# Reworked last-quad epilogue: finishing work shared among Vector, Scalar and Pool, with regrouped final stores and reordered Pool loop

A Trainium2 kernel in raw Bass, reviewed for correctness before it was run.

## The reference

~~~python
import numpy as np
import jax
import jax.numpy as jnp
def _softmax(x, axis=-1):
    return jax.nn.softmax(x, axis=axis)
def _gelu(x):
    return jax.nn.gelu(x, approximate=True)
def _silu(x):
    return jax.nn.silu(x)
def _sigmoid(x):
    return jax.nn.sigmoid(x)
def _layernorm(x, axis=-1, eps=1e-05):
    m = jnp.mean(x, axis=axis, keepdims=True)
    v = jnp.var(x, axis=axis, keepdims=True)
    return (x - m) / jnp.sqrt(v + eps)
def _scatter_add(tgt, idx, src, axis=0):
    return tgt.at[idx].add(src)
def _segment_sum(src, seg, n):
    return jax.ops.segment_sum(src, seg, n)
kernel_name = 'mk_adj_resnorm_d1_adj_r2_b0c785'
def setup_inputs(seed: int=0):
    np.random.seed(seed)
    _w = jnp.asarray
    def _rec_inputs():
        import jax
        import jax.numpy as jnp
        _gk = jax.random.key(seed)
        x = -0.0005207 + 1.001 * jax.random.normal(jax.random.fold_in(_gk, 1), (4096, 128), jnp.float32)
        _a = jax.random.bernoulli(jax.random.fold_in(_gk, 2), 0.00390625, (4096, 4096))
        _a = jnp.logical_or(_a, jnp.swapaxes(_a, -1, -2))
        _a = jnp.logical_or(_a, jnp.eye(4096, dtype=bool))
        adj = _a.astype(jnp.int32)
        return (x, adj)
    x, adj = _rec_inputs()
    def _L0_gnn_setup():
        import jax, jax.numpy as jnp
        import numpy as np
        N = 4096
        IN_CH = 128
        HID = 128
        NEG_INF = -1000000000.0
        key = jax.random.key(seed)
        ks = jax.random.split(key, 7)
        inlayer = jax.random.normal(ks[0], (N, IN_CH), dtype=jnp.float32)
        adj_mat = jax.random.randint(ks[1], (N, N), 0, 2, dtype=jnp.int32)
        s0 = (6.0 / (IN_CH + HID)) ** 0.5
        s1 = (6.0 / (HID + 1)) ** 0.5
        W = jax.random.uniform(ks[2], (HID, IN_CH), jnp.float32, -s0, s0)
        w1 = jax.random.uniform(ks[3], (1, HID), jnp.float32, -s1, s1)
        b1 = jax.random.uniform(ks[4], (1,), jnp.float32, -s1, s1)
        w2 = jax.random.uniform(ks[5], (1, HID), jnp.float32, -s1, s1)
        b2 = jax.random.uniform(ks[6], (1,), jnp.float32, -s1, s1)
        return {'inlayer': inlayer, 'adj_mat': adj_mat, 'W': W, 'w1': w1, 'b1': b1, 'w2': w2, 'b2': b2}
    _L0_gnn_all = _L0_gnn_setup()
    _L0_gnn_in = {k: v for k, v in _L0_gnn_all.items() if k in ('W', 'w1', 'b1', 'w2', 'b2')}
    del _L0_gnn_all
    return {'x': x, 'adj': adj, 'L0_gnn_W': _L0_gnn_in['W'], 'L0_gnn_w1': _L0_gnn_in['w1'], 'L0_gnn_b1': _L0_gnn_in['b1'], 'L0_gnn_w2': _L0_gnn_in['w2'], 'L0_gnn_b2': _L0_gnn_in['b2']}
def reference(x, adj, L0_gnn_W, L0_gnn_w1, L0_gnn_b1, L0_gnn_w2, L0_gnn_b2):
    import jax
    import jax.numpy as jnp
    def _L0_gnn_ref(inlayer, adj_mat, W, w1, b1, w2, b2):
        import jax, jax.numpy as jnp
        import numpy as np
        N = 4096
        IN_CH = 128
        HID = 128
        NEG_INF = -1000000000.0
        in_fts = W @ inlayer.T
        f1 = (w1 @ in_fts).T + b1
        f2 = (w2 @ in_fts).T + b2
        logits = f1 + f2.T
        bias_mat = jnp.where(adj_mat > 0, 0.0, NEG_INF).astype(logits.dtype)
        coefs = jax.nn.softmax(jax.nn.leaky_relu(logits) + bias_mat, axis=-1)
        vals = coefs @ inlayer
        return vals
    x = _layernorm(x + _L0_gnn_ref(x, adj, L0_gnn_W, L0_gnn_w1, L0_gnn_b1, L0_gnn_w2, L0_gnn_b2), axis=-1)
    return x
_drawn_inputs = setup_inputs
def setup_inputs(seed=0):
    import zlib
    import numpy as np
    out = dict(_drawn_inputs(seed))
    spreads = {}
    factors = {}
    for name, (base, spread) in spreads.items():
        noise = np.random.default_rng([zlib.crc32(name.encode()), seed]).standard_normal(out[name].shape)
        drawn = base * np.exp(spread * noise) if base else spread * noise
        out[name] = jnp.asarray(drawn.astype(out[name].dtype))
    for name, factor in factors.items():
        out[name] = (out[name] * factor).astype(out[name].dtype)
    return out
~~~

## The kernel before

This version passed the check below.

Parts that the change does not touch are left out, as marked.

~~~python
from contextlib import ExitStack
import concourse.bass as bass
from concourse import mybir
ALU = mybir.AluOpType
ACT = mybir.ActivationFunctionType
F32 = mybir.dt.float32
F16 = mybir.dt.float16
BF16 = mybir.dt.bfloat16
FP8 = mybir.dt.float8e5
I32 = mybir.dt.int32
U32 = mybir.dt.uint32
I8 = mybir.dt.int8
AX_X = mybir.AxisListType.X
P = 128
SQ = 32
NEG_SLOPE = 0.01
NEG_INF = 1.0e9
EPS = 1.0e-5
SCALE = 64.0
LOW = 2048.0
TINY = 2.0 ** -60
F2_SPAN = 13.8
F_ABS = 31.0
X_MAX = 510.0
X_MIN = 0.25
EDGE = -68.0
MINUS = 0x3C3C3C3C
PLUS = 0x80808080
def gat_kernel(nc, x, adj, W, w1, b1, w2, b2, out):
    N, D = x.shape
    NT = N // P
    QT = 4
    NQ = NT // QT
    A = P // SQ
    JA = N // A
    NK = JA // SQ
    KB = 4
    NB = NK // KB
    G = P // SQ
    DV = D + 1
    BCH = 4
    CN = NK // BCH
    NXB = NK // KB
    TB = G * JA
# ... lines 45 to 49 left out
    with ExitStack() as ctx:
        def sb(name, shape, dt):
            return ctx.enter_context(nc.sbuf_tensor(name, shape, dt))
        def sem(name):
            return ctx.enter_context(nc.semaphore(name))
# ... lines 55 to 101 left out
        gsum = sb("gsum", [P, NT], F32)
        mrow = sb("mrow", [P, NT], F32)
        ea = sb("ea", [P, 2, NT], F32)
        ac = sb("ac", [P, 2, NT], F32)
        xt8 = sb("xt8", [P, NB], F32)
        xt1 = sb("xt1", [P, 1], F32)
        xeps = sb("xeps", [P, DV], F32)
        ntot = sb("ntot", [P, QT, DV], F32)
        rec = sb("rec", [P, QT], F32)
        bns = sb("bns", [P, 2, QT, 6], F32)
        mv = sb("mv", [P, 2, QT, 2], F32)
        vpe = sb("vpe", [P, QT], F32)
        mhalf = sb("mhalf", [P, QT], F32)
        rstd = sb("rstd", [P, 2, QT], F32)
        nmr = sb("nmr", [P, 2, QT], F32)
        own = sb("own", [P, 3, QT], F32)
        rec_l, vpe_l, rstd_l = (own[:, i] for i in range(3))
        gnmax = sb("gnmax", [P, 1], F32)
        gden = sb("gden", [P, 1], F32)
        ps = ctx.enter_context(nc.psum_tensor("ps", [P, 8, 512], F32))
        STAT_BANK = (3, 7)
        FIRST = 3
        w_in = sem("w_in")
        w12_in = sem("w12_in")
        b12_in = sem("b12_in")
        xl_in = [sem(f"xl_in{i}") for i in range(BCH)]
        xn_in = sem("xn_in")
        nat_in = [sem(f"nat_in{i}") for i in range(QT)]
        ident_zero = sem("ident_zero")
        same_step = sem("same_step")
        consts_ready = sem("consts_ready")
        pick_ready = sem("pick_ready")
# ... lines 134 to 163 left out
        rows_ready = sem("rows_ready")
        row_step = sem("row_step")
        ea_ready = sem("ea_ready")
        y_act = sem("y_act")
        y_ready = [sem(f"y_ready{m}") for m in range(2)]
        hi_ready = [sem(f"hi_ready{m}") for m in range(2)]
        table_ready = [sem(f"table_ready{m}") for m in range(2)]
        xt1_ready = sem("xt1_ready")
        xsum_made = sem("xsum_made")
        xeps_ready = sem("xeps_ready")
        sign_ready = sem("sign_ready")
        cast_done = sem("cast_done")
        comb_done = sem("comb_done")
        turn_done = sem("turn_done")
        plus_ready = sem("plus_ready")
        sums_made = sem("sums_made")
        sums_out = sem("sums_out")
        sums_added = sem("sums_added")
        low_lifted = sem("low_lifted")
        total_ready = sem("total_ready")
        rec_ready = sem("rec_ready")
        y_done = sem("y_done")
        bn_step = sem("bn_step")
        mv_ready = sem("mv_ready")
        pool_step = sem("pool_step")
        rstd_ready = sem("rstd_ready")
        out_ready = sem("out_ready")
        last_step = sem("last_step")
        last_var_ready = sem("last_var_ready")
        last_rstd_ready = sem("last_rstd_ready")
        last_ready = sem("last_ready")
        last_stored = sem("last_stored")
        out_stored = [sem(f"out_stored{i}") for i in range(2)]
        flag_ready = sem("flag_ready")
        g_adj_in = sem("g_adj_in")
        g_f2_made = sem("g_f2_made")
        g_f2_ready = sem("g_f2_ready")
        g_step = sem("g_step")
        g_max_ready = sem("g_max_ready")
        g_exp_ready = sem("g_exp_ready")
        g_turned = sem("g_turned")
        g_pt_ready = sem("g_pt_ready")
        g_sum_made = sem("g_sum_made")
        g_out_ready = sem("g_out_ready")
        g_rstd = sem("g_rstd")
        g_stored = sem("g_stored")
        steps_begun = {e.engine: sem(f"steps_begun_{n}") for n, e in
# ... lines 211 to 216 left out
        EARLY = 4
        AHEAD = 3
        block = ctx.enter_context(nc.Block())
        def fast(eng):
            eng.wait_ge(flag_ready, 1)
            return eng.value_load(flag[0:1, 0:1], min_val=0, max_val=1)
        def apart(eng):
            eng.sem_inc(steps_begun[eng.engine], 1)
        def load_x(eng, a, h):
            bs = slice(h * NB // BCH, (h + 1) * NB // BCH)
            eng.dma_start(xl[a * SQ:(a + 1) * SQ, :].rearrange("r (b n) -> r b n", b=NB)[:, bs],
                          x_cols[a][:, bs]).then_inc(xl_in[h], 16)
        def load_part(eng, t, c, a):
            dst = nat[a * SQ:(a + 1) * SQ, c, :].rearrange("s (g c) -> s g c", g=G)
            eng.dma_start(dst, adj_v[t, a]).then_inc(nat_in[c], 16)
        @block.sync
        def _(sp):
            def load_near(t, c):
                for a in range(A // 2):
                    load_part(sp, t, c, a)
            def load_tile(q, c):
                sp.wait_ge(cast_done, QT * q + c - QT + 1)
                apart(sp)
                load_near(QT * q + c, c)
            sp.dma_start(wsb[0:P // 2, :], W[0:P // 2, :]).then_inc(w_in, 16)
            for a in range(A // 2):
                load_x(sp, a, 0)
            for h in range(1, BCH):
                for a in range(A // 2):
                    load_x(sp, a, h)
            for t in range(QT):
                load_near(t, t)
            for c in range(AHEAD):
                load_tile(1, c)
            go = fast(sp)
            with sp.If(go):
                def load_quad(q, first=0):
                    for c in range(first, QT):
                        load_tile(q, c)
                load_quad(1, first=AHEAD)
                load_quad(2)
                load_quad(3)
                with sp.Fori(2, NQ // 2) as turn:
                    load_quad(2 * turn)
                    load_quad(2 * turn + 1)
                sp.wait_ge(out_ready, NQ - 1)
                for g in range(G):
                    sp.dma_start(out_g[NQ - 2, g], ybt[g * SQ:(g + 1) * SQ, 0]).then_inc(last_stored, 16)
                for c in range(QT):
                    sp.wait_ge(last_ready, c + 1)
                    for g in range(G):
                        sp.dma_start(out_g[NQ - 1, g][:, c],
                                     post[g * SQ:(g + 1) * SQ, 1, 0, c, 0:D]).then_inc(last_stored, 16)
                sp.wait_ge(out_stored[0], 16 * G * (NQ // 2 - 1))
                sp.wait_ge(out_stored[1], 16 * G * (NQ // 2 - 1))
                sp.wait_ge(last_stored, 16 * G * (QT + 1))
            with sp.Else():
                for c in range(QT):
                    sp.wait_ge(nat_in[c], 16 * A * (2 if c < AHEAD else 1))
                sp.wait_ge(cast_done, EARLY)
                with sp.Fori(0, NQ) as q:
                    for c in range(QT):
                        for g in range(G):
                            sp.dma_start(nat[g * SQ:(g + 1) * SQ, 0, :], adj_g[QT * q + c, g]).then_inc(g_adj_in, 16)
                        sp.wait_ge(g_out_ready, QT * q + c + 1)
                        apart(sp)
                        for g in range(G):
                            sp.dma_start(out_g[q, g][:, c],
                                         ybt[g * SQ:(g + 1) * SQ, 1, 0, :]).then_inc(g_stored, 16)
                        sp.wait_ge(g_stored, 16 * G * (QT * q + c + 1))
                        apart(sp)
            sp.nop()
        @block.gpsimd
        def _(pool):
# ... lines 291 to 303 left out
            pool.affine_select(out=same[:, :], in_=same[:, :], compare_op=ALU.is_ge, fill=0.0, base=0,
                               pattern=[[-SQ, A], [0, SQ]], channel_multiplier=1).then_inc(same_step, 1)
            pool.wait_ge(same_step, 2)
            pool.affine_select(out=same[:, :], in_=same[:, :], compare_op=ALU.is_ge, fill=0.0, base=SQ - 1,
                               pattern=[[SQ, A], [0, SQ]], channel_multiplier=-1).then_inc(consts_ready, 1)
            pool.wait_ge(f1_made, 2)
            pool.wait_ge(cast_done, 3)
            for g in range(G):
                pool.dma_start(xn[g * SQ:(g + 1) * SQ, :, :], x_g[g]).then_inc(xn_in, 16)
            pool.wait_ge(f1n_ready, G)
            pool.wait_ge(gst_ready, 2)
            pool.tensor_scalar(gsum[:, :], f1n[:, :], gst[:, 0:1], None, ALU.add).then_inc(row_step, 1)
            pool.tensor_scalar(ea[:, 1, :], f1n[:, :], NEG_SLOPE, None, ALU.mult).then_inc(row_step, 1)
            pool.wait_ge(row_step, 2)
            pool.tensor_scalar(mrow[:, :], gsum[:, :], 0.0, NEG_SLOPE, ALU.min, ALU.mult).then_inc(row_step, 1)
            pool.tensor_scalar(ea[:, 0, :], gsum[:, :], 0.0, None, ALU.max).then_inc(row_step, 1)
            pool.wait_ge(row_step, 4)
            pool.tensor_tensor(mrow[:, :], mrow[:, :], ea[:, 0, :], ALU.add).then_inc(row_step, 1)
            pool.wait_ge(row_step, 5)
            pool.tensor_tensor(ea[:, 0, :], gsum[:, :], mrow[:, :], ALU.subtract)
            pool.tensor_tensor(ea[:, 1, :], ea[:, 1, :], mrow[:, :], ALU.subtract).then_inc(ea_ready, 1)
            pool.tensor_tensor(rng[:, 0:1], gst[:, 0:1], gst[:, 1:2], ALU.add).then_inc(rng_step, 1)
            pool.tensor_scalar(rng[:, 1:2], gst[:, 0:1], gst[:, 1:2], None, ALU.max).then_inc(rng_step, 1)
            pool.wait_ge(rng_step, 2)
            pool.tensor_tensor(rng[:, 1:2], rng[:, 1:2], gst[:, 2:3], ALU.add).then_inc(rng_step, 1)
            pool.tensor_scalar(rng[:, 0:1], rng[:, 0:1], F2_SPAN, None, ALU.is_le).then_inc(rng_step, 1)
            pool.tensor_scalar(rng[:, 2:3], gst[:, 3:4], X_MAX ** 2, None, ALU.is_le).then_inc(rng_step, 1)
            pool.tensor_scalar(rng[:, 3:4], gst[:, 3:4], X_MIN ** 2 * NK * D, None, ALU.is_ge).then_inc(rng_step, 1)
            pool.wait_ge(rng_step, 6)
            pool.tensor_scalar(rng[:, 1:2], rng[:, 1:2], F_ABS, None, ALU.is_le).then_inc(rng_step, 1)
            pool.tensor_tensor(rng[:, 2:3], rng[:, 2:3], rng[:, 3:4], ALU.mult).then_inc(rng_step, 1)
            pool.wait_ge(rng_step, 8)
            pool.tensor_tensor(rng[:, 0:1], rng[:, 0:1], rng[:, 1:2], ALU.mult).then_inc(rng_step, 1)
            pool.wait_ge(rng_step, 9)
            pool.tensor_scalar(flag[:, :], rng[:, 0:1], rng[:, 2:3], None, ALU.mult).then_inc(flag_ready, 1)
            go = fast(pool)
            with pool.If(go):
                def rows(q, s):
                    pool.wait_ge(mv_ready, q + 1)
                    apart(pool)
                    pool.tensor_scalar(nmr[:, s], mv[:, s, :, 0], -1.0, None, ALU.mult)
                    pool.tensor_scalar(vpe[:, :], mv[:, s, :, 1], EPS, None, ALU.add).then_inc(pool_step, 1)
                    pool.wait_ge(pool_step, 2 * q + 1)
                    pool.tensor_tensor(rstd[:, s], vpe[:, :], mhalf[:, :], ALU.pow).then_inc(pool_step, 1)
                    pool.wait_ge(pool_step, 2 * q + 2)
                    pool.tensor_tensor(nmr[:, s], nmr[:, s], rstd[:, s], ALU.mult).then_inc(rstd_ready, 1)
                def store(q, s):
                    pool.wait_ge(out_ready, q + 1)
                    apart(pool)
                    for g in range(G):
                        pool.dma_start(out_g[q, g], ybt[g * SQ:(g + 1) * SQ, s]).then_inc(out_stored[s], 16)
                rows(0, 0)
                with pool.Fori(1, NQ // 2) as turn:
                    rows(2 * turn - 1, 1)
                    store(2 * turn - 2, 0)
                    rows(2 * turn, 0)
                    store(2 * turn - 1, 1)
                for c in range(QT):
                    pool.wait_ge(last_var_ready, c + 1)
                    pool.tensor_tensor(rstd_l[:, c:c + 1], vpe_l[:, c:c + 1], mhalf[:, 0:1],
                                       ALU.pow).then_inc(last_rstd_ready, 1)
            with pool.Else():
                with pool.Fori(0, NT) as t:
                    pool.wait_ge(mv_ready, t + 1)
                    apart(pool)
                    pool.tensor_scalar(vpe[:, 0:1], mv[:, 0, 0, 1:2], EPS, None, ALU.add).then_inc(pool_step, 1)
                    pool.wait_ge(pool_step, t + 1)
                    pool.tensor_tensor(rstd[:, 0, 0:1], vpe[:, 0:1], mhalf[:, 0:1], ALU.pow).then_inc(g_rstd, 1)
            pool.nop()
        @block.scalar
        def _(act):
            act.dma_start(wsb[P // 2:P, :], W[P // 2:P, :]).then_inc(w_in, 16)
            for h in range(BCH):
                for a in range(A // 2, A):
                    load_x(act, a, h)
            def load_far(t, c):
                for a in range(A // 2, A):
                    load_part(act, t, c, a)
            def signs(t, c, between=None):
                for g in range(G):
                    ins = act.activation(sgn[:, c, g * JA:(g + 1) * JA], f2b[:, :], ACT.Sign,
                                         bias=nf1l[:, bass.ds(G * t + g, 1)], scale=-1.0)
                    if g == 1 and between:
                        between()
                ins.then_inc(sign_ready, 1)
            def xT_out(b):
                act.wait_ge(x_turned, b + 1)
                act.activation(xT[:, b * 512:(b + 1) * 512], ps[:, 4 + b % 2, :], ACT.Copy,
                               accum_out=xt8[:, b:b + 1]).then_inc(xT_ready, 1)
            def f2_sums(n0, n1):
                act.wait_ge(xv_ready, 1)
                for n in range(n0, n1):
                    ins = act.activation(junk[:, n * D:(n + 1) * D], xv[:, n * D:(n + 1) * D], ACT.Copy, accum_out=f2raw[:, n:n + 1])
                ins.then_inc(f2raw_act, 1)
            def square(h):
                act.wait_ge(xl_in[h], 16 * A)
# ... lines 400 to 405 left out
            def scales(m, src):
                act.wait_ge(exp_ready, 2 - m)
                act.activation(cs[:, m, :], src[:, :], ACT.Copy, scale=SCALE * LOW).then_inc(cs_ready[m], 1)
                act.activation(btv[m][:, :, D], src[:, :], ACT.Copy, scale=SCALE).then_inc(den_hi[m], 1)
            def scale_act(h):
                act.wait_ge(cs_ready[0], 1)
                act.wait_ge(table_ready[1], h + 1)
                for i in range(CN):
                    ins = act.activation(ybuf[:, h, i], xl_chunk(h)[:, i], ACT.Copy,
                                         scale=cs[:, 0, h * CN + i:h * CN + i + 1])
                ins.then_inc(y_act, 1)
            def rows_out():
                act.wait_ge(nf1_made, 2)
# ... lines 419 to 480 left out
            act.wait_ge(ea_ready, 1)
            act.activation(ac[:, :, :], ea[:, :, :], ACT.Exp).then_inc(rows_ready, 1)
            act.wait_ge(rows_ready, 1)
            act.activation(ac[:, 0, :], ac[:, 0, :], ACT.Copy, scale=0.5).then_inc(rows_ready, 1)
            go = fast(act)
            with act.If(go):
                def ahead(q, c, n, loaded=False):
# ... lines 488 to 491 left out
                    signs(t, slot)
                def evacuate(q, s, c):
                    act.wait_ge(sums_made, QT * q + c + 1)
                    if c == 0 and not (isinstance(q, int) and q < 2):
                        act.wait_ge(total_ready, q - 1)
                    for m in range(2):
                        ins = act.activation(post[:, s, m, c, :], ps[:, 2 * c + m, 0:2 * DV], ACT.Copy,
                                             scale=ac[:, m, bass.ds(QT * q + c, 1)])
                    ins.then_inc(sums_out, 1)
                def normalise(q, s):
                    act.wait_ge(rstd_ready, q + 1)
                    for c in range(QT):
                        ins = act.activation(ybt[:, s, c, :], ybt[:, s, c, :], ACT.Identity,
                                             bias=nmr[:, s, c:c + 1], scale=rstd[:, s, c:c + 1])
                    ins.then_inc(out_ready, 1)
                LEAD = 6
                def quad(q, s, leads=(LEAD,) * QT):
# ... lines 509 to 515 left out
                ahead(0, 0, 4, True)
                evacuate(0, 0, 0)
                ahead(0, 1, 4, True)
                evacuate(0, 0, 1)
                ahead(0, 2, 4, True)
                evacuate(0, 0, 2)
                ahead(0, 3, 4)
                ahead(0, 3, 5)
                evacuate(0, 0, 3)
                ahead(0, 3, 6)
                quad(1, 1)
                with act.Fori(1, NQ // 2 - 1) as turn:
                    quad(2 * turn, 0)
                    quad(2 * turn + 1, 1)
                quad(NQ - 2, 0, (LEAD,) * 2)
                for c in range(QT):
                    evacuate(NQ - 1, 1, c)
                    if c == 2:
                        normalise(NQ - 2, 0)
            with act.Else():
                P_nat = sgn[:, :].rearrange("p t n -> p (t n)").bitcast(F32)
                with act.Fori(0, NT) as t:
                    act.wait_ge(g_max_ready, t + 1)
                    act.activation(P_nat, P_nat, ACT.Exp, bias=gnmax[:, 0:1],
                                   accum_out=gden[:, 0:1]).then_inc(g_exp_ready, 1)
            act.nop()
        @block.vector
        def _(dve):
            def xv_product(h):
                dve.wait_ge(xl_in[h], 16 * A)
                dve.tensor_tensor(xv_chunk(h), xl_chunk(h), v2_rows, ALU.mult).then_inc(xv_ready, 1)
            def f2_sum(h):
                dve.wait_ge(xv_ready, h + 1)
                dve.tensor_reduce(f2raw[:, h * CN:(h + 1) * CN], xv_chunk(h), AX_X, ALU.add).then_inc(f2raw_ready, 1)
            def f2_rows():
                dve.transpose(f2b.rearrange("p (b r k) -> p b k r", r=SQ, k=KB),
                              f2l.rearrange("p (b k o) -> p b k o", k=KB, o=1).to_broadcast([P, NB, KB, SQ])
                              ).then_inc(f2b_ready, 1)
            def spread_f1(part, n0, n1, bank, at):
                w = n1 - n0
                dve.wait_ge(f1_made, part + 1)
                dve.scalar_tensor_tensor(out=f1s[:, :, n0:n1],
                                         in0=ps[:, bank, None, at:at + w].to_broadcast([P, A, w]),
                                         scalar=b12[:, 0:1],
                                         in1=same.rearrange("p (a s) -> p a s", a=A)[:, :, 0:1].to_broadcast([P, A, w]),
                                         op0=ALU.add, op1=ALU.mult).then_inc(f1s_ready, 1)
            def stat_max(j, c0, c1):
                w = c1 - c0
# ... lines 564 to 567 left out
                dve.tensor_scalar(stdiag[0:w, c0:c1], ident[0:w, 0:w], stmax[0:w, j:j + 1], None,
                                  ALU.mult).then_inc(diag_ready, 1)
            def stat_out(j, c0, c1):
                dve.wait_ge(gst_made, j + 1)
                dve.tensor_copy(gst[:, c0:c1], ps[:, STAT_BANK[j], 64 + c0:64 + c1]).then_inc(gst_ready, 1)
                dve.wait_ge(gst_ready, j + 1)
            def scale_x(m, h):
                part = slice(h * CN, (h + 1) * CN)
                dve.tensor_tensor(ybuf[:, h], xl_chunk(h), cs[:, m, part, None].to_broadcast([P, CN, D]),
                                  ALU.mult).then_inc(y_ready[m], 1)
            def low_x(m, h):
                part = slice(h * CN, (h + 1) * CN)
                dve.wait_ge(hi_ready[m], h + 1)
                dve.scalar_tensor_tensor(out=btv[m][:, part, DV:DV + D], in0=btv[m][:, part, 0:D], scalar=-LOW,
                                         in1=ybuf[:, h], op0=ALU.mult, op1=ALU.add).then_inc(table_ready[m], 1)
            def low_den(m):
                dve.wait_ge(den_hi[m], 1)
                dve.scalar_tensor_tensor(out=btv[m][:, :, DV + D], in0=btv[m][:, :, D], scalar=-LOW, in1=cs[:, m, :],
                                         op0=ALU.mult, op1=ALU.add).then_inc(den_ready[m], 1)
            def cast(t, c, q):
                dve.wait_ge(nat_in[c], 16 * A * (q + 1))
                dve.tensor_scalar(mn[:, c % 2], nat[:, c], 0, EDGE, ALU.is_gt, ALU.mult).then_inc(cast_done, 1)
            def combine(t, c):
                dve.wait_ge(cast_done, t + 1)
# ... lines 592 to 683 left out
            with dve.If(go):
# ... lines 685 to 690 left out
                def moments(q, s):
                    if isinstance(q, int) and q == 0:
                        dve.wait_ge(xn_in, 16 * G)
                        dve.wait_ge(xeps_ready, 1)
                    dve.wait_ge(sums_out, QT * (q + 1))
                    dve.tensor_tensor(post[:, s, 0], post[:, s, 0], post[:, s, 1], ALU.add).then_inc(sums_added, 1)
                    dve.wait_ge(sums_added, q + 1)
                    dve.tensor_tensor(post[:, s, 1, :, 0:DV], post[:, s, 0, :, DV:2 * DV],
                                      xeps[:, None, :].to_broadcast([P, QT, DV]), ALU.add).then_inc(low_lifted, 1)
                    dve.wait_ge(low_lifted, q + 1)
                    dve.scalar_tensor_tensor(out=ntot[:, :, :], in0=post[:, s, 1, :, 0:DV], scalar=1.0 / LOW,
                                             in1=post[:, s, 0, :, 0:DV], op0=ALU.mult,
                                             op1=ALU.add).then_inc(total_ready, 1)
                    dve.wait_ge(total_ready, q + 1)
                    dve.reciprocal(rec[:, :], ntot[:, :, D]).then_inc(rec_ready, 1)
                    dve.wait_ge(rec_ready, q + 1)
                    if not (isinstance(q, int) and q < 2):
                        dve.wait_ge(out_stored[s], 8 * G * (q - s))
                    apart(dve)
                    for c in range(QT):
                        dve.scalar_tensor_tensor(out=ybt[:, s, c, :], in0=ntot[:, c, 0:D], scalar=rec[:, c:c + 1],
                                                 in1=xn[:, bass.ds(QT * q + c, 1), :].rearrange("p o d -> p (o d)"),
                                                 op0=ALU.mult, op1=ALU.add).then_inc(y_done, 1)
                    dve.wait_ge(y_done, QT * (q + 1))
                    for c in range(QT):
                        dve.bn_stats(bns[:, s, c, :], ybt[:, s, c, :]).then_inc(bn_step, 1)
                    dve.wait_ge(bn_step, QT * (q + 1))
                    apart(dve)
                    for c in range(QT):
                        ins = dve.bn_aggr(mv[:, s, c, :], bns[:, s, c, :])
                    ins.then_inc(mv_ready, 1)
                def quad(q, s):
                    pair(2 * q, q, 0)
                    moments(q - 2, s)
                    pair(2 * q + 1, q, 1)
                pair(2, 1, 0)
                pair(3, 1, 1)
                quad(2, 0)
                quad(3, 1)
                with dve.Fori(2, NQ // 2) as turn_q:
                    quad(2 * turn_q, 0)
                    quad(2 * turn_q + 1, 1)
                q, s = NQ - 1, 1
                TAIL = 7
                def finish(c):
                    t = QT * q + c
                    done = TAIL * c
                    def step(ins):
                        nonlocal done
                        done += 1
                        ins.then_inc(last_step, 1)
                        dve.wait_ge(last_step, done)
                    dve.wait_ge(sums_out, t + 1)
                    step(dve.tensor_tensor(post[:, s, 0, c], post[:, s, 0, c], post[:, s, 1, c], ALU.add))
                    step(dve.tensor_tensor(post[:, s, 1, c, 0:DV], post[:, s, 0, c, DV:2 * DV], xeps[:, :], ALU.add))
                    total, rows = post[:, s, 1, c, DV:2 * DV], post[:, s, 0, c, 0:D]
                    step(dve.scalar_tensor_tensor(out=total, in0=post[:, s, 1, c, 0:DV], scalar=1.0 / LOW,
                                                  in1=post[:, s, 0, c, 0:DV], op0=ALU.mult, op1=ALU.add))
                    step(dve.reciprocal(rec_l[:, c:c + 1], total[:, D:DV]))
                    step(dve.scalar_tensor_tensor(out=rows, in0=total[:, 0:D], scalar=rec_l[:, c:c + 1],
                                                  in1=xn[:, t, :], op0=ALU.mult, op1=ALU.add))
                    step(dve.bn_stats(bns[:, s, c, :], rows))
                    step(dve.bn_aggr(mv[:, s, c, :], bns[:, s, c, :]))
                    dve.tensor_scalar(vpe_l[:, c:c + 1], mv[:, s, c, 1:2], EPS, None,
                                      ALU.add).then_inc(last_var_ready, 1)
                def normalise(c):
                    dve.wait_ge(last_rstd_ready, c + 1)
                    rows = post[:, s, 0, c, 0:D]
                    dve.tensor_scalar(rows, rows, mv[:, s, c, 0:1], rstd_l[:, c:c + 1],
                                      ALU.subtract, ALU.mult).then_inc(last_ready, 1)
                moments(NQ - 2, 0)
                dve.wait_ge(rstd_ready, NQ - 2)
                for c in range(QT):
                    finish(c)
                    if c:
                        normalise(c - 1)
                normalise(QT - 1)
            with dve.Else():
                f2r = bt[:, 0].bitcast(F32)[:, 0:N]
                z = bt[:, 1].bitcast(F32)[:, 0:N]
                s_nat = sgn[:, :].rearrange("p t n -> p (t n)").bitcast(F32)
                pT = msk[:, 0:2].rearrange("p t m n -> p (t m n)").bitcast(F32)
                dve.wait_ge(sign_ready, EARLY)
                dve.wait_ge(sums_made, EARLY)
                for j in range(2 * A):
                    dve.wait_ge(g_f2_made, j + 1)
                    dve.tensor_copy(f2r[:, j * 512:(j + 1) * 512].rearrange("p (t g s) -> p t g s", g=G, s=SQ),
                                    ps[:, j % 2, :].rearrange("p (t s g) -> p t g s", g=G, s=SQ)).then_inc(g_f2_ready, 1)
                dve.wait_ge(g_f2_ready, 2 * A)
                dve.wait_ge(xn_in, 16 * G)
                STEPS = 7
                with dve.Fori(0, NT) as t:
                    dve.tensor_scalar(z, f2r, f1n[:, bass.ds(t, 1)], None, ALU.add).then_inc(g_step, 1)
                    dve.wait_ge(g_step, STEPS * t + 1)
                    dve.scalar_tensor_tensor(out=z, in0=z, scalar=NEG_SLOPE, in1=z, op0=ALU.mult,
                                             op1=ALU.max).then_inc(g_step, 1)
                    dve.wait_ge(g_adj_in, 16 * G * (t + 1))
                    dve.tensor_scalar(s_nat.rearrange("p (t g s) -> p t g s", g=G, s=SQ),
                                      nat[:, 0, :].rearrange("p (t s g) -> p t g s", g=G, s=SQ), 0, 1.0,
                                      ALU.is_gt, ALU.subtract).then_inc(g_step, 1)
                    dve.wait_ge(g_step, STEPS * t + 3)
                    dve.scalar_tensor_tensor(out=s_nat, in0=s_nat, scalar=NEG_INF, in1=z, op0=ALU.mult,
                                             op1=ALU.add).then_inc(g_step, 1)
                    dve.wait_ge(g_step, STEPS * t + 4)
                    dve.tensor_reduce(gnmax[:, 0:1], s_nat, AX_X, ALU.max, negate=True).then_inc(g_max_ready, 1)
                    for j in range(NXB):
                        dve.wait_ge(g_turned, NXB * t + j + 1)
                        dve.tensor_copy(pT[:, j * 512:(j + 1) * 512], ps[:, j % 2, :]).then_inc(g_pt_ready, 1)
                    dve.reciprocal(rec[:, 0:1], gden[:, 0:1]).then_inc(g_step, 1)
                    dve.wait_ge(g_step, STEPS * t + 5)
                    dve.wait_ge(g_sum_made, t + 1)
                    dve.scalar_tensor_tensor(out=ybt[:, 0, 0, :], in0=ps[:, 2, 0:D], scalar=rec[:, 0:1],
                                             in1=xn[:, bass.ds(t, 1), :].rearrange("p o d -> p (o d)"),
                                             op0=ALU.mult, op1=ALU.add).then_inc(g_step, 1)
                    dve.wait_ge(g_step, STEPS * t + 6)
                    dve.bn_stats(bns[:, 0, 0, :], ybt[:, 0, 0, :]).then_inc(g_step, 1)
                    dve.wait_ge(g_step, STEPS * t + 7)
                    apart(dve)
                    dve.bn_aggr(mv[:, 0, 0, :], bns[:, 0, 0, :]).then_inc(mv_ready, 1)
                    dve.wait_ge(g_rstd, t + 1)
                    apart(dve)
                    dve.tensor_scalar(ybt[:, 1, 0, :], ybt[:, 0, 0, :], mv[:, 0, 0, 0:1], rstd[:, 0, 0:1],
                                      ALU.subtract, ALU.mult).then_inc(g_out_ready, 1)
            dve.nop()
        @block.tensor
        def _(pe):
# ... lines 817 to 870 left out
            f1_columns(7)
            def edge_sums(c, m, n0=0, n1=NK):
                for n in range(n0, n1):
                    ins = pe.matmul(ps[:, 2 * c + m, 0:2 * DV], mask_f[c][m][:, n // KB, n % KB, :], btv[m][:, n, :],
# ... lines 875 to 879 left out
            def plus_sums(h, tiles):
                for t in tiles:
                    pe.wait_ge(plus_ready, t + 1)
                    ins = chunk_sums(t, 0, h)
                    if h == BCH - 1:
                        ins.then_inc(sums_made, 1)
            pe.wait_ge(turn_done, 1)
            pe.wait_ge(den_ready[1], 1)
# ... lines 888 to 911 left out
            plus_sums(1, [2])
            plus_sums(2, range(3))
            pe.wait_ge(gst_ready, 2)
            pe.wait_ge(nf1l_ready, 2)
            pe.wait_ge(turn_done, 4)
            edge_sums(3, 1)
            plus_sums(3, range(3))
            for h in range(BCH):
                plus_sums(h, [3])
            go = fast(pe)
            with pe.If(go):
                def tile(t, c):
                    pe.wait_ge(sums_out, t - QT + 1)
                    pe.wait_ge(turn_done, t + 1)
                    apart(pe)
                    edge_sums(c, 1)
                    pe.wait_ge(plus_ready, t + 1)
                    apart(pe)
                    edge_sums(c, 0).then_inc(sums_made, 1)
                with pe.Fori(1, NQ) as q:
                    for c in range(QT):
                        tile(QT * q + c, c)
            with pe.Else():
                P_nat = sgn[:, :].rearrange("p t n -> p (t n)").bitcast(F32)
                pT = msk[:, 0:2].rearrange("p t m n -> p (t m n)").bitcast(F32)
                for j in range(2 * A):
                    a, half = j // 2, j % 2
                    if j >= 2:
                        pe.wait_ge(g_f2_ready, j - 1)
                    pe.matmul(ps[:, j % 2, :], ident[:, a * SQ:a * SQ + 1].to_broadcast([P, P]),
                              f2b[:, half * 512:(half + 1) * 512], start=True, stop=True).then_inc(g_f2_made, 1)
                pe.wait_ge(g_f2_ready, 2 * A)
                pe.wait_ge(xn_in, 16 * G)
                with pe.Fori(0, NT) as t:
                    pe.wait_ge(g_exp_ready, t + 1)
                    for j in range(NXB):
                        if j >= 2:
                            pe.wait_ge(g_pt_ready, NXB * t + j - 1)
                        for k in range(KB):
                            n = j * KB + k
                            ins = pe.transpose(ps[:, j % 2, k * P:(k + 1) * P], P_nat[:, n * P:(n + 1) * P], ident[:, :])
                        ins.then_inc(g_turned, 1)
                    pe.wait_ge(g_pt_ready, NXB * t + NXB)
                    for n in range(NK):
                        ins = pe.matmul(ps[:, 2, 0:D], pT[:, n * P:(n + 1) * P], xn[:, n, :],
                                        start=(n == 0), stop=(n == NK - 1))
                    ins.then_inc(g_sum_made, 1)
            pe.nop()
_INS = ["x", "adj", "L0_gnn_W", "L0_gnn_w1", "L0_gnn_b1", "L0_gnn_w2", "L0_gnn_b2"]
def kernel(**inputs):
# ... lines 962 to 966 left out
    for name in _INS:
        a = np.ascontiguousarray(inputs[name])
        arrays[f"in_{name}"] = a
        args.append(nc.dram_tensor(f"in_{name}", a.shape, mybir.dt.from_np(a.dtype), kind="ExternalInput").ap())
    out = nc.dram_tensor("out", inputs["x"].shape, F32, kind="ExternalOutput").ap()
# ... lines 972 to 975 left out
~~~

## The change

The change shortens the tail after the last matmuls. ScalarE evacuates the minus half of the last two tiles as soon as the new `minus_made` semaphore allows, and VectorE folds the plus half straight from PSUM with one fused multiply-add. Tiles 0 and 1 of the last quad are finished as a pair, and ScalarE normalises the first three tiles using a bias that Pool prepares in `nmr_l`. The final stores are grouped as two tiles, one tile and one tile, with the last one split between the SP and ACT queues, and Pool now issues each store before the next quad's row statistics.

~~~diff
--- before.py
+++ after.py
@@ -113,10 +113,10 @@
         vpe = sb("vpe", [P, QT], F32)
         mhalf = sb("mhalf", [P, QT], F32)
         rstd = sb("rstd", [P, 2, QT], F32)
         nmr = sb("nmr", [P, 2, QT], F32)
-        own = sb("own", [P, 3, QT], F32)
-        rec_l, vpe_l, rstd_l = (own[:, i] for i in range(3))
+        own = sb("own", [P, 4, QT], F32)
+        rec_l, vpe_l, rstd_l, nmr_l = (own[:, i] for i in range(4))
         gnmax = sb("gnmax", [P, 1], F32)
         gden = sb("gden", [P, 1], F32)
         ps = ctx.enter_context(nc.psum_tensor("ps", [P, 8, 512], F32))
         STAT_BANK = (3, 7)
@@ -175,8 +175,9 @@
         cast_done = sem("cast_done")
         comb_done = sem("comb_done")
         turn_done = sem("turn_done")
         plus_ready = sem("plus_ready")
+        minus_made = sem("minus_made")
         sums_made = sem("sums_made")
         sums_out = sem("sums_out")
         sums_added = sem("sums_added")
         low_lifted = sem("low_lifted")
@@ -191,8 +192,9 @@
         last_step = sem("last_step")
         last_var_ready = sem("last_var_ready")
         last_rstd_ready = sem("last_rstd_ready")
         last_ready = sem("last_ready")
+        last_scale_step = sem("last_scale_step")
         last_stored = sem("last_stored")
         out_stored = [sem(f"out_stored{i}") for i in range(2)]
         flag_ready = sem("flag_ready")
         g_adj_in = sem("g_adj_in")
@@ -228,8 +230,11 @@
                           x_cols[a][:, bs]).then_inc(xl_in[h], 16)
         def load_part(eng, t, c, a):
             dst = nat[a * SQ:(a + 1) * SQ, c, :].rearrange("s (g c) -> s g c", g=G)
             eng.dma_start(dst, adj_v[t, a]).then_inc(nat_in[c], 16)
+        def store_last(eng, c, w, g):
+            eng.dma_start(out_g[NQ - 1, g][:, c:c + w],
+                          post[g * SQ:(g + 1) * SQ, 1, 0, c:c + w, 0:D]).then_inc(last_stored, 16)
         @block.sync
         def _(sp):
             def load_near(t, c):
                 for a in range(A // 2):
@@ -261,16 +266,18 @@
                     load_quad(2 * turn + 1)
                 sp.wait_ge(out_ready, NQ - 1)
                 for g in range(G):
                     sp.dma_start(out_g[NQ - 2, g], ybt[g * SQ:(g + 1) * SQ, 0]).then_inc(last_stored, 16)
-                for c in range(QT):
-                    sp.wait_ge(last_ready, c + 1)
+                for i, (c, w) in enumerate(((0, 2), (2, 1))):
+                    sp.wait_ge(last_ready, i + 1)
                     for g in range(G):
-                        sp.dma_start(out_g[NQ - 1, g][:, c],
-                                     post[g * SQ:(g + 1) * SQ, 1, 0, c, 0:D]).then_inc(last_stored, 16)
+                        store_last(sp, c, w, g)
+                sp.wait_ge(last_ready, 3)
+                for g in range(G // 2):
+                    store_last(sp, QT - 1, 1, g)
                 sp.wait_ge(out_stored[0], 16 * G * (NQ // 2 - 1))
                 sp.wait_ge(out_stored[1], 16 * G * (NQ // 2 - 1))
-                sp.wait_ge(last_stored, 16 * G * (QT + 1))
+                sp.wait_ge(last_stored, 16 * G * 4)
             with sp.Else():
                 for c in range(QT):
                     sp.wait_ge(nat_in[c], 16 * A * (2 if c < AHEAD else 1))
                 sp.wait_ge(cast_done, EARLY)
@@ -353,16 +360,23 @@
                     for g in range(G):
                         pool.dma_start(out_g[q, g], ybt[g * SQ:(g + 1) * SQ, s]).then_inc(out_stored[s], 16)
                 rows(0, 0)
                 with pool.Fori(1, NQ // 2) as turn:
+                    store(2 * turn - 2, 0)
                     rows(2 * turn - 1, 1)
-                    store(2 * turn - 2, 0)
+                    store(2 * turn - 1, 1)
                     rows(2 * turn, 0)
-                    store(2 * turn - 1, 1)
-                for c in range(QT):
-                    pool.wait_ge(last_var_ready, c + 1)
-                    pool.tensor_tensor(rstd_l[:, c:c + 1], vpe_l[:, c:c + 1], mhalf[:, 0:1],
+                for i, (c, w) in enumerate(((0, 2), (2, 1), (3, 1))):
+                    pool.wait_ge(last_var_ready, i + 1)
+                    pool.tensor_tensor(rstd_l[:, c:c + w], vpe_l[:, c:c + w], mhalf[:, 0:w],
                                        ALU.pow).then_inc(last_rstd_ready, 1)
+                    if c < QT - 1:
+                        pool.tensor_scalar(nmr_l[:, c:c + w], mv[:, 1, c:c + w, 0], -1.0, None,
+                                           ALU.mult).then_inc(last_scale_step, 1)
+                        pool.wait_ge(last_scale_step, 2 * i + 1)
+                        pool.wait_ge(last_rstd_ready, i + 1)
+                        pool.tensor_tensor(nmr_l[:, c:c + w], nmr_l[:, c:c + w], rstd_l[:, c:c + w],
+                                           ALU.mult).then_inc(last_scale_step, 1)
             with pool.Else():
                 with pool.Fori(0, NT) as t:
                     pool.wait_ge(mv_ready, t + 1)
                     apart(pool)
@@ -527,12 +541,30 @@
                 with act.Fori(1, NQ // 2 - 1) as turn:
                     quad(2 * turn, 0)
                     quad(2 * turn + 1, 1)
                 quad(NQ - 2, 0, (LEAD,) * 2)
-                for c in range(QT):
-                    evacuate(NQ - 1, 1, c)
-                    if c == 2:
-                        normalise(NQ - 2, 0)
+                def evacuate_minus(c):
+                    t = NT - QT + c
+                    act.wait_ge(minus_made, t - EARLY + 1)
+                    act.activation(post[:, 1, 1, c, :], ps[:, 2 * c + 1, 0:2 * DV], ACT.Copy,
+                                   scale=ac[:, 1, t:t + 1]).then_inc(sums_out, 1)
+                def normalise_last(i, c, w):
+                    act.wait_ge(last_scale_step, 2 * (i + 1))
+                    for k in range(c, c + w):
+                        rows = post[:, 1, 0, k, 0:D]
+                        ins = act.activation(rows, rows, ACT.Identity, bias=nmr_l[:, k:k + 1],
+                                             scale=rstd_l[:, k:k + 1])
+                    ins.then_inc(last_ready, 1)
+                evacuate(NQ - 1, 1, 0)
+                evacuate(NQ - 1, 1, 1)
+                evacuate_minus(2)
+                normalise(NQ - 2, 0)
+                normalise_last(0, 0, 2)
+                evacuate_minus(3)
+                normalise_last(1, 2, 1)
+                act.wait_ge(last_ready, 3)
+                for g in range(G // 2, G):
+                    store_last(act, QT - 1, 1, g)
             with act.Else():
                 P_nat = sgn[:, :].rearrange("p t n -> p (t n)").bitcast(F32)
                 with act.Fori(0, NT) as t:
                     act.wait_ge(g_max_ready, t + 1)
@@ -730,42 +762,66 @@
                 with dve.Fori(2, NQ // 2) as turn_q:
                     quad(2 * turn_q, 0)
                     quad(2 * turn_q + 1, 1)
                 q, s = NQ - 1, 1
-                TAIL = 7
-                def finish(c):
+                steps = 0
+                def step(ins):
+                    nonlocal steps
+                    steps += 1
+                    ins.then_inc(last_step, 1)
+                def finish(c, w):
+                    total, rows = post[:, s, 1, c:c + w, DV:2 * DV], post[:, s, 0, c:c + w, 0:D]
+                    step(dve.scalar_tensor_tensor(out=total, in0=low_part(c, w), scalar=1.0 / LOW,
+                                                  in1=post[:, s, 0, c:c + w, 0:DV], op0=ALU.mult, op1=ALU.add))
+                    dve.wait_ge(last_step, steps)
+                    step(dve.reciprocal(rec_l[:, c:c + w], total[:, :, D]))
+                    dve.wait_ge(last_step, steps)
+                    for i in range(w):
+                        step(dve.scalar_tensor_tensor(out=rows[:, i], in0=total[:, i, 0:D],
+                                                      scalar=rec_l[:, c + i:c + i + 1], in1=xn[:, QT * q + c + i, :],
+                                                      op0=ALU.mult, op1=ALU.add))
+                    dve.wait_ge(last_step, steps)
+                    for i in range(w):
+                        step(dve.bn_stats(bns[:, s, c + i, :], rows[:, i]))
+                    dve.wait_ge(last_step, steps)
+                    for i in range(w):
+                        step(dve.bn_aggr(mv[:, s, c + i, :], bns[:, s, c + i, :]))
+                    dve.wait_ge(last_step, steps)
+                    dve.tensor_scalar(vpe_l[:, c:c + w], mv[:, s, c:c + w, 1], EPS, None,
+                                      ALU.add).then_inc(last_var_ready, 1)
+                def low_part(c, w):
+                    return post[:, s, 1, c:c + w, 0:DV] if c == 0 else post[:, s, 0, c:c + w, DV:2 * DV]
+                def lift(c):
+                    dve.wait_ge(sums_out, QT * q + c + 1)
+                    low = post[:, s, 1, c, DV:2 * DV]
+                    step(dve.tensor_tensor(low, low, xeps[:, :], ALU.add))
+                def join(c):
                     t = QT * q + c
-                    done = TAIL * c
-                    def step(ins):
-                        nonlocal done
-                        done += 1
-                        ins.then_inc(last_step, 1)
-                        dve.wait_ge(last_step, done)
-                    dve.wait_ge(sums_out, t + 1)
-                    step(dve.tensor_tensor(post[:, s, 0, c], post[:, s, 0, c], post[:, s, 1, c], ALU.add))
-                    step(dve.tensor_tensor(post[:, s, 1, c, 0:DV], post[:, s, 0, c, DV:2 * DV], xeps[:, :], ALU.add))
-                    total, rows = post[:, s, 1, c, DV:2 * DV], post[:, s, 0, c, 0:D]
-                    step(dve.scalar_tensor_tensor(out=total, in0=post[:, s, 1, c, 0:DV], scalar=1.0 / LOW,
-                                                  in1=post[:, s, 0, c, 0:DV], op0=ALU.mult, op1=ALU.add))
-                    step(dve.reciprocal(rec_l[:, c:c + 1], total[:, D:DV]))
-                    step(dve.scalar_tensor_tensor(out=rows, in0=total[:, 0:D], scalar=rec_l[:, c:c + 1],
-                                                  in1=xn[:, t, :], op0=ALU.mult, op1=ALU.add))
-                    step(dve.bn_stats(bns[:, s, c, :], rows))
-                    step(dve.bn_aggr(mv[:, s, c, :], bns[:, s, c, :]))
-                    dve.tensor_scalar(vpe_l[:, c:c + 1], mv[:, s, c, 1:2], EPS, None,
-                                      ALU.add).then_inc(last_var_ready, 1)
-                def normalise(c):
-                    dve.wait_ge(last_rstd_ready, c + 1)
-                    rows = post[:, s, 0, c, 0:D]
-                    dve.tensor_scalar(rows, rows, mv[:, s, c, 0:1], rstd_l[:, c:c + 1],
-                                      ALU.subtract, ALU.mult).then_inc(last_ready, 1)
+                    dve.wait_ge(sums_made, t + 1)
+                    dve.wait_ge(last_step, steps)
+                    step(dve.scalar_tensor_tensor(out=post[:, s, 0, c], in0=ps[:, 2 * c, 0:2 * DV],
+                                                  scalar=ac[:, 0, t:t + 1], in1=post[:, s, 1, c], op0=ALU.mult,
+                                                  op1=ALU.add))
+                    dve.wait_ge(last_step, steps)
                 moments(NQ - 2, 0)
                 dve.wait_ge(rstd_ready, NQ - 2)
-                for c in range(QT):
-                    finish(c)
-                    if c:
-                        normalise(c - 1)
-                normalise(QT - 1)
+                dve.wait_ge(sums_out, QT * q + 2)
+                step(dve.tensor_tensor(post[:, s, 0, 0:2], post[:, s, 0, 0:2], post[:, s, 1, 0:2], ALU.add))
+                dve.wait_ge(last_step, steps)
+                step(dve.tensor_tensor(post[:, s, 1, 0:2, 0:DV], post[:, s, 0, 0:2, DV:2 * DV],
+                                       xeps[:, None, :].to_broadcast([P, 2, DV]), ALU.add))
+                dve.wait_ge(last_step, steps)
+                finish(0, 2)
+                lift(2)
+                join(2)
+                finish(2, 1)
+                lift(3)
+                join(3)
+                finish(3, 1)
+                dve.wait_ge(last_rstd_ready, 3)
+                rows = post[:, s, 0, QT - 1, 0:D]
+                dve.tensor_scalar(rows, rows, mv[:, s, QT - 1, 0:1], rstd_l[:, QT - 1:QT], ALU.subtract,
+                                  ALU.mult).then_inc(last_ready, 1)
             with dve.Else():
                 f2r = bt[:, 0].bitcast(F32)[:, 0:N]
                 z = bt[:, 1].bitcast(F32)[:, 0:N]
                 s_nat = sgn[:, :].rearrange("p t n -> p (t n)").bitcast(F32)
@@ -923,9 +979,9 @@
                 def tile(t, c):
                     pe.wait_ge(sums_out, t - QT + 1)
                     pe.wait_ge(turn_done, t + 1)
                     apart(pe)
-                    edge_sums(c, 1)
+                    edge_sums(c, 1).then_inc(minus_made, 1)
                     pe.wait_ge(plus_ready, t + 1)
                     apart(pe)
                     edge_sums(c, 0).then_inc(sums_made, 1)
                 with pe.Fori(1, NQ) as q:
~~~

## The check

The check is the build for the chip, then a run in the instruction-level simulator with its race detector on. The run must end, and the outputs must be finite and agree with the reference within bounds. The ways it can end:

A. it passes
B. a data race: two accesses to the same memory (SBUF, PSUM or DRAM) that nothing orders, a PSUM bank conflict among them
C. a semaphore race: a wait that different increments can meet, or an increment or clear that is not ordered with a wait and can change what the wait sees
D. deadlock or hang: instructions wait on each other for ever, whether the build finds the cycle, the simulator stops, or the run times out
E. NaN or inf turns up in an output or on the way
F. wrong values: finite, but they differ from the reference by more than the check allows
G. a read of memory that was never written or still holds another tile's data, or an access out of bounds
H. the build refuses the kernel: no space, an operand or instruction that the hardware rules do not allow, or a check of the builder such as low-precision accumulation
I. the chip stops the program with an error

## The review, before the run

Constants: NT=32, QT=4, NQ=8, G=4, DV=129, EARLY=4. The last quad holds tiles 28 to 31.

**Pool loop order.** The sequence is now rows0, store0, rows1, store1, and so on up to store5, rows6. `store(q)` needs `out_ready >= q+1`, which comes from ACT `normalise(q)`, which needs only `rows(q)`. Nothing before `normalise(q)` needs `rows(q+1)`. `moments(6)` waits for `out_stored[0] >= 192`, which is stores 0, 2 and 4 at 64 each. Reuse of `nmr[:, s]` is ordered more strictly than before. Safe.

**`minus_made`.** PE increments it once per tile from t=4, so tile t leaves t-3. ACT waits for `t - EARLY + 1`, which is 27 and 28. Only PE increments it. Safe.

**PSUM.** `evacuate_minus(2)` reads bank 5 while PE fills bank 4. `evacuate_minus(3)` reads bank 7 while PE may fill bank 6 or DVE may read bank 4. `join(2)` and `join(3)` read banks 4 and 6 after `sums_made` 31 and 32, when PE has finished with those banks. There is one PSUM tensor input per DVE instruction. Safe.

**`sums_out`.** Evacuations bring it to 28, then 29, 30, 31 and 32, all from ACT. DVE waits for 28, 30, 31 and 32. PE never waits above 28. Safe.

**`post[:, 1]`.** `evacuate(7,1,0)` waits for `total_ready >= 6`, so `moments(5)` has read its data. `lift` adds `xeps` to the low half, and `join` carries it into `post[:, s, 0, c, DV:2*DV]`. `low_part` picks that slice when c is not 0. The sum equals the old one. Each dependent DVE stage waits on `last_step` with the running count. Safe.

**`ac` read by DVE.** ACT wrote it long before the `sums_out` increments on which DVE waits. Safe, given ACT's program order.

**`nmr_l` and `rstd_l`.** `last_scale_step` goes 1, 2, 3, 4 on Pool alone. ACT waits for 2 and 4. The multiply has waited for `last_rstd_ready`, so ACT sees both operands. Safe.

**Deadlock in the tail.** `normalise_last(0)` needs `finish(0,2)`, which needs `sums_out` 30. `lift(3)` needs `evacuate_minus(3)`, which follows `normalise_last(0)`. No cycle.

**`last_stored`.** SP issues 4+4+4+2 DMAs and ACT issues 2, so 16 × 16 = 256 = `16 * G * 4`. The wait needs every one of them. Safe.

**`last_ready`: the least trusted place.** Previously only DVE incremented it. Now ACT increments it in `normalise_last(0, 0, 2)` and `normalise_last(1, 2, 1)`, and DVE increments it in the final `tensor_scalar(...).then_inc(last_ready, 1)`. SP consumes partial counts through `sp.wait_ge(last_ready, i + 1)`.

The first ACT increment precedes DVE's. ACT runs `evacuate_minus(3)` after `normalise_last(0)`, and DVE's `lift(3)` waits for that evacuation through `sums_out` 32.

The second ACT increment has no such edge. After `evacuate_minus(3)`, ACT waits for `last_scale_step >= 4` and normalises tile 30. DVE's increment needs `sums_made` 32, its own `finish(3, 1)` and `last_rstd_ready >= 3`. Pool's third `pow` waits only for `last_var_ready`, never for ACT. So SP's wait for 2 can be met by ACT's first and second increments, or by ACT's first and DVE's. In the second case SP would store `post[:, 1, 0, 2, 0:D]` while ACT is still normalising it.

With usual timing ACT is well ahead, so the values would likely be right. Nothing orders the two increments, though, and DVE's increment is not ordered with SP's wait for 2. The waits for 3 on SP and ACT are sound because they need all three. A separate semaphore for DVE's tile, as the kernel does with `y_act` and `y_ready`, would remove the ambiguity.

**Build and numerics.** `own` grows by 16 bytes per partition and two semaphores are added. Slices `[P, w]`, `rows[:, i]` and `total[:, :, D]` have matching shapes. Numerics differ only in rounding order.

Chances: A 0.17, B 0.06, C 0.70, D 0.02, E 0.01, F 0.01, G 0.01, H 0.02, I 0.00.

Forecast: C

## The result

The version failed with a semaphore race.

~~~text
SemaphoreRace: DVE (I-2162) increments semaphore 183:last_ready from 2 to 3 and is not ordered after SP (I-275)'s wait for it >= 2, which can be met by Activation (I-1483) (incremented it to 2) and also by this update: on hardware the wait may pass after either.
~~~

## The repair

A later version passed the same check. Against the failing version:

~~~diff
--- before.py
+++ after.py
@@ -188,18 +188,19 @@
         mv_ready = sem("mv_ready")
         pool_step = sem("pool_step")
         rstd_ready = sem("rstd_ready")
         out_ready = sem("out_ready")
         last_step = sem("last_step")
         last_var_ready = sem("last_var_ready")
         last_rstd_ready = sem("last_rstd_ready")
         last_ready = sem("last_ready")
         last_scale_step = sem("last_scale_step")
+        tile_ready = sem("tile_ready")
         last_stored = sem("last_stored")
         out_stored = [sem(f"out_stored{i}") for i in range(2)]
         flag_ready = sem("flag_ready")
         g_adj_in = sem("g_adj_in")
         g_f2_made = sem("g_f2_made")
         g_f2_ready = sem("g_f2_ready")
         g_step = sem("g_step")
         g_max_ready = sem("g_max_ready")
         g_exp_ready = sem("g_exp_ready")
@@ -265,19 +266,19 @@
                     load_quad(2 * turn)
                     load_quad(2 * turn + 1)
                 sp.wait_ge(out_ready, NQ - 1)
                 for g in range(G):
                     sp.dma_start(out_g[NQ - 2, g], ybt[g * SQ:(g + 1) * SQ, 0]).then_inc(last_stored, 16)
                 for i, (c, w) in enumerate(((0, 2), (2, 1))):
                     sp.wait_ge(last_ready, i + 1)
                     for g in range(G):
                         store_last(sp, c, w, g)
-                sp.wait_ge(last_ready, 3)
+                sp.wait_ge(tile_ready, 1)
                 for g in range(G // 2):
                     store_last(sp, QT - 1, 1, g)
                 sp.wait_ge(out_stored[0], 16 * G * (NQ // 2 - 1))
                 sp.wait_ge(out_stored[1], 16 * G * (NQ // 2 - 1))
                 sp.wait_ge(last_stored, 16 * G * 4)
             with sp.Else():
                 for c in range(QT):
                     sp.wait_ge(nat_in[c], 16 * A * (2 if c < AHEAD else 1))
                 sp.wait_ge(cast_done, EARLY)
@@ -555,19 +556,19 @@
                                              scale=rstd_l[:, k:k + 1])
                     ins.then_inc(last_ready, 1)
                 evacuate(NQ - 1, 1, 0)
                 evacuate(NQ - 1, 1, 1)
                 evacuate_minus(2)
                 normalise(NQ - 2, 0)
                 normalise_last(0, 0, 2)
                 evacuate_minus(3)
                 normalise_last(1, 2, 1)
-                act.wait_ge(last_ready, 3)
+                act.wait_ge(tile_ready, 1)
                 for g in range(G // 2, G):
                     store_last(act, QT - 1, 1, g)
             with act.Else():
                 P_nat = sgn[:, :].rearrange("p t n -> p (t n)").bitcast(F32)
                 with act.Fori(0, NT) as t:
                     act.wait_ge(g_max_ready, t + 1)
                     act.activation(P_nat, P_nat, ACT.Exp, bias=gnmax[:, 0:1],
                                    accum_out=gden[:, 0:1]).then_inc(g_exp_ready, 1)
             act.nop()
@@ -814,19 +815,19 @@
                 lift(2)
                 join(2)
                 finish(2, 1)
                 lift(3)
                 join(3)
                 finish(3, 1)
                 dve.wait_ge(last_rstd_ready, 3)
                 rows = post[:, s, 0, QT - 1, 0:D]
                 dve.tensor_scalar(rows, rows, mv[:, s, QT - 1, 0:1], rstd_l[:, QT - 1:QT], ALU.subtract,
-                                  ALU.mult).then_inc(last_ready, 1)
+                                  ALU.mult).then_inc(tile_ready, 1)
             with dve.Else():
                 f2r = bt[:, 0].bitcast(F32)[:, 0:N]
                 z = bt[:, 1].bitcast(F32)[:, 0:N]
                 s_nat = sgn[:, :].rearrange("p t n -> p (t n)").bitcast(F32)
                 pT = msk[:, 0:2].rearrange("p t m n -> p (t m n)").bitcast(F32)
                 dve.wait_ge(sign_ready, EARLY)
                 dve.wait_ge(sums_made, EARLY)
                 for j in range(2 * A):
                     dve.wait_ge(g_f2_made, j + 1)
~~~

## Which parts matter

Each of these was run through the same check:

- only the part of the repair at lines 197 to 197 (from `last_stored = sem("last_stored")`) of the failing version: failed with a semaphore race, as before
- the repair without its part at lines 274 to 274 (from `sp.wait_ge(last_ready, 3)`) of the failing version: deadlocked ("DeadlockException: Deadlock detected! / simulate(): machine quiescent with 5 timeline(s) still parked — deadlock: /   core 0 I-280: parked on SemWait { wait: SyncWait { sync_type: semaphore, id: 183, ant_name: Some("last_ready"), wait_mode: sem_ge_imm, wait_value: Some(3), wait_reg: None }, receive_overhead_ns: 0 }")
- the repair without its part at lines 564 to 564 (from `act.wait_ge(last_ready, 3)`) of the failing version: deadlocked ("DeadlockException: Deadlock detected! / simulate(): machine quiescent with 5 timeline(s) still parked — deadlock: /   core 0 I-1485: parked on SemWait { wait: SyncWait { sync_type: semaphore, id: 183, ant_name: Some("last_ready"), wait_mode: sem_ge_imm, wait_value: Some(3), wait_reg: None }, receive_overhead_ns: 4 }")
- the repair without its part at lines 823 to 823 (from `ALU.mult).then_inc(last_ready, 1)`) of the failing version: failed with a semaphore race, as before

## Why

**The fault.** In the failing version two engines increment `last_ready`, and a partial count is taken to mean one particular tile. ScalarE increments it twice, through `ins.then_inc(last_ready, 1)` in `normalise_last(0, 0, 2)` and `normalise_last(1, 2, 1)`. VectorE increments it once, in the final `dve.tensor_scalar(rows, rows, mv[:, s, QT - 1, 0:1], ...)`. SP stores after `sp.wait_ge(last_ready, i + 1)`. For i = 1 this is a wait for 2, and the store that follows is of slot c = 2, which is tile 4 × 7 + 2 = 30.

**What orders the three increments.** ScalarE's first is ordered before VectorE's. ScalarE runs `normalise_last(0, 0, 2)`, then `evacuate_minus(3)`, which raises `sums_out` to 32. VectorE's `lift(3)` waits for `QT * q + c + 1` = 32.

ScalarE's second has no such edge. It follows a wait for `last_scale_step` at 4, which Pool supplies in its second pass. VectorE's increment follows `last_rstd_ready` at 3, and Pool's third `pow` waits for `last_var_ready` at 3. Neither of those waits is for ScalarE's second increment or for anything that follows it. ScalarE's second increment and VectorE's increment can therefore arrive in either order.

**How the message comes about.** In the simulated run ScalarE took the count to 2 and VectorE took it from 2 to 3. The checker reports that VectorE's update is not ordered after SP's wait for 2, and that this update could have met the wait as well. The waits for 3 on SP and ScalarE need all three increments, so they are unambiguous.

**What the repair does.** It gives VectorE's tile its own semaphore, `tile_ready`. The line that removes the race is the one that moves VectorE's increment there. With it, only ScalarE increments `last_ready`, in its own program order, so a count of 2 means both of its normalisations have finished. The repair without this line failed with a semaphore race, as before.

The two changed waits follow from that move. `last_ready` now ends at 2, so a wait for 3 that is left in place can never pass. Leaving SP's old wait gave a deadlock parked on `last_ready` at 3, at I-280. Leaving ScalarE's old wait gave the same at I-1485. Each is a count that no remaining increment supplies, not a cycle of engines. The declaration alone changed nothing and failed as before, but the other three lines need it.

No ordering that the stores need is lost. SP has already waited for `last_ready` at 2 before it waits for `tile_ready`, and ScalarE's two stores read only slot c = 3, which VectorE wrote.

This is a cure and not a silencing, because each count now has one possible meaning. The `minus_made` waits, the Pool reorder, the new `nmr_l` path and the PSUM join in `join(c)` are unchanged by the repair, and the repaired version passed.

**What is not settled.** No run shows VectorE's increment arriving before ScalarE's second one. No run compares the failing version's output with the reference. The two deadlock messages count five parked timelines but print one each.

## On a chip

It could do harm: if VectorE's increment landed before ScalarE's second, SP could start storing tile 30 before or during its in-place normalisation, and wrong rows could reach `out`. That the engines run in parallel and are ordered only by semaphores is stated in the Trainium skill (Trainium Architecture — The Big Picture), and the missing edge is in the code. In the simulated run ScalarE came first, and nothing shown says how often a chip would differ.

## The review in hindsight

The review was right and named the exact instructions. The deciding step was to list every increment of `last_ready` after noticing that its set of writers had changed: "Previously only DVE incremented it. Now ACT increments it".

It then tested each pair of increments for an edge instead of judging them together. It found the edge for the first pair, through `sums_out` 32, and found none for the second, because "Pool's third `pow` waits only for `last_var_ready`, never for ACT".

It also separated the harmless waits for 3 from the ambiguous wait for 2. It did not let likely timing settle the matter, although it said that "ACT is well ahead". The separate semaphore it proposed is the repair that passed. The evidence shows no real flaw in its reasoning.

## What to carry to other kernels

When work moves from one engine to another, list every instruction that increments each shared semaphore, and ask of each wait below the full count which sets of increments could meet it. A partial count does not by itself say which increments made it: look for the order that puts the increments a wait is taken to mean before every other one, and do not take the program order of the issuing engine as that order for DMA completions. When an increment moves to a new semaphore, move every wait that counted on it too: here, leaving either old wait for 3 turned the race into a deadlock.
